# A change to a kernel

A Trainium2 kernel in Tile for eight cores. Each change is traced through the code before it is run; then its result is given, and at the end why.

## The inputs

From the reference program:

~~~python
kernel_name = 'mk_hybrid_d1_jaxref_r8_eeeca3'
~~~

The reference program's inputs, by name, type and shape, before any split over the cores:

~~~text
L0_attn_a_x: bfloat16 [4, 1024, 128]
L0_attn_a_wq: bfloat16 [128, 128]
L0_attn_a_aq: bfloat16 [16, 128]
L0_attn_a_bq: bfloat16 [128, 16]
L0_attn_a_wk: bfloat16 [128, 128]
L0_attn_a_ak: bfloat16 [16, 128]
L0_attn_a_bk: bfloat16 [128, 16]
L0_attn_a_wv: bfloat16 [128, 128]
L0_attn_a_av: bfloat16 [16, 128]
L0_attn_a_bv: bfloat16 [128, 16]
L0_attn_a_wo: bfloat16 [128, 128]
L0_attn_a_ao: bfloat16 [16, 128]
L0_attn_a_bo: bfloat16 [128, 16]
L0_attn_b_Wq: bfloat16 [128, 128]
L0_attn_b_bq: bfloat16 [128]
L0_attn_b_Wkd: bfloat16 [128, 64]
L0_attn_b_bkd: bfloat16 [64]
L0_attn_b_Wku: bfloat16 [32, 256]
L0_attn_b_bku: bfloat16 [256]
L0_attn_b_Wo: bfloat16 [128, 128]
L0_attn_b_bo: bfloat16 [128]
L0_ffn_router_w: bfloat16 [8, 128]
L0_ffn_w1: bfloat16 [8, 512, 128]
L0_ffn_w2: bfloat16 [8, 128, 512]
~~~

## The kernel

This version passes the check below.

~~~python
import math
import ml_dtypes
import numpy as np
import concourse.bass as bass
from concourse import mybir
BF = mybir.dt.bfloat16
F32 = mybir.dt.float32
U32 = mybir.dt.uint32
ACT = mybir.ActivationFunctionType
ALU = mybir.AluOpType
ET = mybir.EngineType
D = 128
H = 16
EPS = 1e-5
SCALE = 1.0 / math.sqrt(8.0)
KB = 1024
LOW, HIGH = 1e-20, 1e30
def input_shard_spec():
    return {"L0_attn_a_x": (("core_a", "core_b"), None, None)}
class Lane:
    def __init__(self):
        self.q = []
        self.due = 0.0
class Side:
    def __init__(self):
        self.lanes = [Lane(), Lane()]
        self.now = 0.0
    def add(self, gen, lane=0):
        ln = self.lanes[lane]
        if not ln.q:
            ln.due = self.now
        ln.q.append(gen)
    def step(self, lane=0):
        ln = self.lanes[lane]
        while ln.q:
            try:
                ln.due = max(ln.due, self.now) + next(ln.q[0])
                return True
            except StopIteration:
                ln.q.pop(0)
        return False
    def advance(self, dt):
        self.now += dt
        for i, ln in enumerate(self.lanes):
            while ln.q and ln.due <= self.now:
                self.step(i)
    def until(self, cond):
        while not cond():
            a = self.step(0)
            b = self.step(1)
            assert a or b
    def drain(self):
        while self.step(0) or self.step(1):
            pass
def kernel(tc, ins, outs):
    nc = tc.nc
    out = outs[0]
    groups = [list(range(8))]
    bf = ml_dtypes.bfloat16
    eye = np.eye(128, dtype=bf)
    hm = np.zeros((128, 16), np.float32)
    for p in range(128):
        hm[p, p // 8] = 1.0
    kk = np.arange(128)[:, None]
    qq = np.arange(64)[None, :]
    dm = np.stack([(kk <= 2 * qq + p) for p in range(2)]).astype(bf)
    qp_np = np.stack([256.0 * np.arange(4)[None, :] + 2 * np.arange(128)[:, None] + a for a in range(2)])
    qp_d = nc.inline_tensor(qp_np.astype(np.float32), name="qp_c")
    ki_d = nc.inline_tensor(np.broadcast_to(np.arange(1024, dtype=np.float32), (128, 1024)).copy(), name="ki_c")
    eye_d = nc.inline_tensor(eye, name="eye_c")
    hm_d = nc.inline_tensor(hm, name="hm_c")
    dm_d = nc.inline_tensor(dm, name="dm_c")
    with (
        tc.sbuf_pool(name="cst", bufs=1) as cst,
        tc.sbuf_pool(name="wk", bufs=2) as wk,
        tc.sbuf_pool(name="pp", bufs=1) as pp,
        tc.psum_pool(name="ps", bufs=1) as ps,
    ):
        cnt = {"big": 0, "hp": 0, "y": 0}
        def big():
            i = cnt["big"] % 3
            cnt["big"] += 1
            return ps.tile([128, 1024], F32, name=f"big{i}", offset=i * 4 * KB)
        def hpt():
            i = cnt["hp"] % 2
            cnt["hp"] += 1
            return ps.tile([128, 1024], F32, name=f"hp{i}", offset=i * 4 * KB)
        def yt():
            i = cnt["y"] % 3
            cnt["y"] += 1
            return ps.tile([128, 2, 128], F32, name=f"y{i}", offset=(4 + i) * 2 * KB)
        def acct():
            return ps.tile([128, 2, H, 9], F32, name="acc", offset=12 * KB)
        def misc(shape, dt):
            return ps.tile(shape, dt, name="misc", offset=14 * KB)
        def pro(i, shape, dt):
            return ps.tile(shape, dt, name=f"pro{i}", offset=i * 2 * KB)
        SP, AC, PL = nc.sync, nc.scalar, nc.gpsimd
        xin = ins["L0_attn_a_x"]
        xk = cst.tile([128, 8, D], BF, name="xk")
        xv = xin[0].rearrange("(k p) d -> p k d", p=128)
        ident = cst.tile([128, 128], BF, name="ident")
        a4 = [cst.tile([64, 128], BF, name=f"a4_{i}") for i in range(2)]
        b4 = [cst.tile([128, 2, 32], BF, name=f"b4_{i}") for i in range(2)]
        w4 = cst.tile([128, 4, 128], BF, name="w4")
        hmt = cst.tile([128, 16], F32, name="hmt")
        dmt = cst.tile([128, 64], BF, name="dmt")
        xo = cst.tile([128, 4, D], BF, name="xo")
        warm = cst.tile([128, 512], BF, name="warm")
        names = ["q", "k", "v", "o"]
        for b in b4:
            nc.vector.memset(b[:], 0.0)
        nc.vector.memset(warm[:], 0.0)
        def ld(eng, dst, src):
            eng.dma_start(out=dst, in_=src)
        def ldw(eng, i):
            ld(eng, w4[:, i, :], ins[f"L0_attn_a_w{names[i]}"][:, :])
        def lda(eng, i):
            ld(eng, a4[i // 2][32 * (i % 2) : 32 * (i % 2) + 16, :], ins[f"L0_attn_a_a{names[i]}"][:, :])
        def ldb(eng, i):
            ld(eng, b4[i // 2][:, i % 2, 0:16], ins[f"L0_attn_a_b{names[i]}"][:, :])
        par_pe = nc.tensor.partition_id() % 2
        nc.scalar.preload_act_table_set("natural_log_exp_and_others")
        ld(SP, xk[:, 4:8, :], xv[:, 4:8, :])
        ld(AC, ident[:], eye_d[:, :])
        ldb(PL, 0)
        ldb(PL, 1)
        ldw(SP, 0)
        lda(AC, 0)
        ldw(SP, 1)
        lda(AC, 1)
        ld(SP, hmt[:], hm_d[:, :])
        ld(AC, xk[:, 0:4, :], xv[:, 0:4, :])
        ldb(PL, 2)
        ldb(PL, 3)
        ldw(SP, 2)
        lda(AC, 2)
        par = nc.sync.partition_id() % 2
        ld(SP, dmt[:], dm_d[bass.ds(par, 1), :, :].rearrange("a p f -> p (a f)"))
        ldw(SP, 3)
        lda(SP, 3)
        xov = xin[0].rearrange("(t p a) d -> a p t d", p=128, a=2)
        ld(SP, xo[:], xov[bass.ds(par, 1)].rearrange("a p t d -> (a p) t d"))
        qpos = cst.tile([128, 4], F32, name="qpos")
        ld(SP, qpos[:], qp_d[bass.ds(par, 1), :, :].rearrange("a p t -> p (a t)"))
        rw = cst.tile([8, 128], BF, name="rw")
        ld(SP, rw[:], ins["L0_ffn_router_w"][:, :])
        w1t = cst.tile([128, 1, 4096], BF, name="w1t")
        w2t = cst.tile([128, 4, 1024], BF, name="w2t")
        nc.sync.dma_start_transpose(out=w1t[:], in_=ins["L0_ffn_w1"][:, :, :].rearrange("e f d -> (e f) d"))
        nc.sync.dma_start_transpose(out=w2t[:], in_=ins["L0_ffn_w2"][:, :, :].rearrange("e d f -> (e d) f"))
        wqb = cst.tile([128, 128], BF, name="wqb")
        ld(SP, wqb[:], ins["L0_attn_b_Wq"][:, :])
        wkd = cst.tile([128, 64], BF, name="wkd")
        ld(SP, wkd[:], ins["L0_attn_b_Wkd"][:, :])
        wku = cst.tile([65, 256], BF, name="wku")
        ld(SP, wku[0:32, :], ins["L0_attn_b_Wku"][:, :])
        ld(SP, wku[32:64, :], ins["L0_attn_b_Wku"][:, :])
        ld(SP, wku[64:65, :], ins["L0_attn_b_bku"][None, :])
        wob = cst.tile([128, 128], BF, name="wob")
        ld(SP, wob[:], ins["L0_attn_b_Wo"][:, :])
        bqb = cst.tile([128, 1], BF, name="bqb")
        ld(SP, bqb[:], ins["L0_attn_b_bq"][:, None])
        bkb = cst.tile([128, 1], BF, name="bkb")
        ld(SP, bkb[:], ins["L0_attn_b_bku"][0:128][:, None])
        bkd = cst.tile([64, 1], BF, name="bkd")
        ld(SP, bkd[:], ins["L0_attn_b_bkd"][:, None])
        bob = cst.tile([1, 128], BF, name="bob")
        ld(SP, bob[:], ins["L0_attn_b_bo"][None, :])
        ones1 = cst.tile([1, 128], BF, name="ones1")
        mhalf = cst.tile([128, 8], F32, name="mhalf")
        econ = cst.tile([128, 2], F32, name="econ")
        iot = cst.tile([128, 8], F32, name="iot")
        bkdf = cst.tile([64, 1], F32, name="bkdf")
        ones128 = cst.tile([128, 128], BF, name="ones128")
        cxs = cst.tile([128, 4, H, 8], BF, name="cxs")
        okc = [cst.tile([128, 2], BF, name=f"okc{i}") for i in range(2)]
        bad = [cst.tile([128, 1], U32, name=f"bad{i}") for i in range(2)]
        xTs = [cst.tile([128, 256], BF, name=f"xT{i}") for i in range(2)]
        combs = [cst.tile([128, 2, 8], F32, name=f"comb{i}") for i in range(2)]
        bkbf = cst.tile([128, 1], F32, name="bkbf")
        epst = cst.tile([128, 1], F32, name="epst")
        p0 = [pp.tile([128, 4, 256], BF, name=f"p0_{i}") for i in range(4)]
        p1 = [pp.tile([128, 4, 256], BF, name=f"p1_{i}") for i in range(3)]
        p2 = [pp.tile([128, 8, 128], BF, name=f"p2_{i}") for i in range(2)]
        p3 = [pp.tile([128, 16, 128], BF, name=f"p3_{i}") for i in range(1)]
        va = [cst.tile([128, 8, H, 9], BF, name=f"va{i}") for i in range(2)]
        qm = cst.tile([128, H, 512], BF, name="qm")
        kt = [cst.tile([128, 8, 128], BF, name=f"kt{i}") for i in range(2)]
        xr = [cst.tile([128, 2, D], F32, name=f"xr{i}") for i in range(2)]
        gla = [cst.tile([64, 8, 256], BF, name=f"gla{i}") for i in range(2)]
        gl = [cst.tile([65, 4, 64, 2], BF, name=f"gl{i}") for i in range(2)]
        x3 = [cst.tile([128, 2, D], F32, name=f"x3_{i}") for i in range(2)]
        bT = [cst.tile([64, 128], BF, name=f"bT{i}") for i in range(2)]
        weff = cst.tile([128, 4, 128], BF, name="weff")
        rT = cst.tile([128, 8], BF, name="rT")
        xnT = cst.tile([128, 1024], BF, name="xnT")
        qt = cst.tile([128, 512], BF, name="qt")
        sched = tc.manual_schedule(engines={ET.PE, ET.Activation, ET.DVE, ET.Pool})
        sched.__enter__()
        nc.vector.memset(epst[:], EPS)
        nc.gpsimd.memset(va[0][:, :, :, 8:9], 1.0)
        for t in p1:
            nc.gpsimd.memset(t[:, :, 0:64], 0.0)
        for t in p3:
            nc.gpsimd.memset(t[:, :, 0:64], 0.0)
        def init_late():
            nc.gpsimd.memset(mhalf[:], -0.5)
            nc.gpsimd.memset(econ[:], math.e)
            for e in range(8):
                nc.gpsimd.memset(iot[:, e : e + 1], float(e))
            nc.gpsimd.memset(va[1][:, :, :, 8:9], 1.0)
            for g in gl:
                nc.gpsimd.memset(g[64:65], 1.0)
            nc.gpsimd.memset(ones1[:], 1.0)
            nc.gpsimd.tensor_copy(bkdf[:], bkd[:])
            nc.gpsimd.tensor_copy(bkbf[:], bkb[:])
            nc.gpsimd.memset(ones128[:], 1.0)
        lnt = []
        for g in range(2):
            lnt.append((
                cst.tile([128, 4, 6], F32, name=f"sta{g}"), cst.tile([128, 4, 2], F32, name=f"mva{g}"),
                cst.tile([128, 4], F32, name=f"rsa{g}"), cst.tile([128, 4, D], BF, name=f"xna{g}"),
            ))
        def ln_stats(g):
            st, mv, rs, xn = lnt[g]
            for t in range(4):
                nc.vector.bn_stats(st[:, t, :], xk[:, 4 * g + t, :])
                if t:
                    nc.vector.bn_aggr(mv[:, t - 1, :], st[:, t - 1, :])
                yield
            nc.vector.bn_aggr(mv[:, 3, :], st[:, 3, :])
        def ln_rstd(g):
            st, mv, rs, xn = lnt[g]
            nc.scalar.activation(rs[:], mv[:, :, 1], ACT.Ln, bias=epst[:])
            nc.scalar.activation(rs[:], rs[:], ACT.Exp, scale=-0.5)
        def ln_norm(g, t):
            st, mv, rs, xn = lnt[g]
            nc.vector.tensor_scalar(
                xn[:, t, :], xk[:, 4 * g + t, :], mv[:, t, 0:1], rs[:, t : t + 1], op0=ALU.subtract, op1=ALU.mult
            )
        def weights_a(i, pt):
            k = 32 * (i % 2)
            nc.tensor.matmul(pt, lhsT=w4[:, i, :], rhs=ident[:], start=True, stop=False)
            nc.tensor.matmul(
                pt, lhsT=a4[i // 2][k : k + 16, :], rhs=bT[i // 2][k : k + 16, :], start=False, stop=True
            )
        def q_proj(g, pt):
            nc.tensor.matmul(
                pt, lhsT=weff[:, 0, :],
                rhs=xnT[:, 512 * g : 512 * g + 512].rearrange("p (j a) -> p a j", a=2)[
                    :, bass.ds(par_pe, 1), :
                ].rearrange("p a j -> p (a j)"),
                start=True, stop=True,
            )
        def mask_q(src, h0, h1, half):
            for h in range(h0, h1):
                nc.vector.tensor_scalar(
                    qm[:, h, 256 * half : 256 * half + 256], src, hmt[:, h : h + 1], None, op0=ALU.mult
                )
        def mask_pool(src, h0, h1, half):
            nc.gpsimd.tensor_tensor(
                qm[:, h0:h1, 256 * half : 256 * half + 256],
                src.unsqueeze(1).to_broadcast([128, h1 - h0, 256]),
                hmt[:, h0:h1].unsqueeze(2).to_broadcast([128, h1 - h0, 256]), op=ALU.mult,
            )
        def v_proj(g, pt):
            for k in range(4):
                nc.tensor.matmul(
                    pt[:, k, :], lhsT=xnT[:, 128 * (4 * g + k) : 128 * (4 * g + k) + 128], rhs=weff[:, 2, :],
                    start=True, stop=True,
                )
        def b_t(i, pt):
            nc.tensor.matmul(pt, lhsT=b4[i][:].rearrange("p a b -> p (a b)"), rhs=ident[:], start=True, stop=True)
        wm = pro(6, [128, 512], F32)
        def warmup(n):
            for i in range(n):
                nc.tensor.matmul(wm[:, 0:128], lhsT=warm[:, 0:128], rhs=warm[:, 0:128], start=True, stop=True)
        warmup(28)
        list(ln_stats(1))
        ln_rstd(1)
        bps = pro(0, [64, 128], F32)
        b_t(0, bps[:])
        nc.scalar.mul(bT[0][:], bps[:], 1.0 / 16.0)
        wps = [pro(i, [128, 128], F32) for i in (1, 2, 3)]
        for i in range(2):
            weights_a(i, wps[i][:])
        nc.scalar.copy(weff[:, 0, :], wps[0][:])
        nc.scalar.copy(weff[:, 1, :], wps[1][:])
        tp = pro(4, [128, 4, 128], BF)
        for t in range(4):
            ln_norm(1, t)
            nc.tensor.transpose(tp[:, t, :], lnt[1][3][:, t, :], ident[:])
        ls0 = ln_stats(0)
        next(ls0)
        next(ls0)
        nc.vector.tensor_copy(xnT[:, 512:1024], tp[:].rearrange("p n f -> p (n f)"))
        bps = pro(0, [64, 128], F32)
        b_t(1, bps[:])
        nc.scalar.mul(bT[1][:], bps[:], 1.0 / 16.0)
        warmup(4)
        qp = pro(5, [128, 256], F32)
        q_proj(1, qp[:])
        kp = misc([128, 512], F32)
        nc.tensor.matmul(kp[:], lhsT=weff[:, 1, :], rhs=xnT[:, 512:1024], start=True, stop=True)
        weights_a(2, wps[2][:])
        next(ls0)
        nc.vector.tensor_copy(qt[:, 256:512], qp[:])
        nc.scalar.copy(kt[0][:, 4:8, :].rearrange("p k s -> p (k s)"), kp[:])
        nc.scalar.copy(weff[:, 2, :], wps[2][:])
        list(ls0)
        ln_rstd(0)
        warmup(6)
        mask_pool(qt[:, 256:512], 12, 16, 1)
        done = set()
        def start_v():
            vp = misc([128, 4, 128], F32)
            v_proj(1, vp)
            nc.scalar.copy(va[0][:, 4:8, :, 0:8], vp[:].rearrange("p k (h d) -> p k h d", h=H))
        def startup2():
            yield 0.6
            tp = misc([128, 4, 128], BF)
            for t in range(0, 4, 2):
                ln_norm(0, t)
                ln_norm(0, t + 1)
                yield 0.8
            for t in range(4):
                nc.tensor.transpose(tp[:, t, :], lnt[0][3][:, t, :], ident[:])
            yield 0.5
            nc.vector.tensor_copy(xnT[:, 0:512], tp[:].rearrange("p n f -> p (n f)"))
            yield 0.7
            kp = misc([128, 512], F32)
            nc.tensor.matmul(kp[:], lhsT=weff[:, 1, :], rhs=xnT[:, 0:512], start=True, stop=True)
            yield 0.5
            nc.vector.tensor_copy(kt[0][:, 0:4, :].rearrange("p k s -> p (k s)"), kp[:])
            yield 0.5
            vp = misc([128, 4, 128], F32)
            v_proj(0, vp)
            yield 0.5
            nc.vector.tensor_copy(va[0][:, 0:4, :, 0:8], vp[:].rearrange("p k (h d) -> p k h d", h=H))
            done.add("kv0")
            yield 0.6
            qp = misc([128, 256], F32)
            q_proj(0, qp[:])
            yield 0.6
            nc.vector.tensor_copy(qt[:, 0:256], qp[:])
            for h in range(4, 16, 4):
                mask_pool(qt[:, 0:256], h, h + 4, 0)
            init_late()
            for h in range(0, 4, 2):
                yield 0.6
                mask_q(qt[:, 0:256], h, h + 2, 0)
            done.add("q0")
            yield 0.6
            wps = misc([128, 128], F32)
            weights_a(3, wps[:])
            yield 0.6
            nc.vector.tensor_copy(weff[:, 3, :], wps[:])
            yield 0.6
            rps = misc([128, 8], F32)
            nc.tensor.matmul(rps[:], lhsT=rw[:], rhs=ident[0:8, 0:8], start=True, stop=True)
            yield 0.6
            nc.vector.tensor_copy(rT[:], rps[:])
            yield 0.6
        pc = [0, 0, 0, 0]
        def diag_units(half):
            u = []
            for r in range(4):
                nh = (4, 4, 8, 16)[r]
                for g in range(16 // nh):
                    u.append((half, 4 * half + r, r, range(nh * g, nh * g + nh)))
            return u
        def full_units():
            return [(1, kb, None, range(4 * g, 4 * g + 4)) for g in range(4) for kb in range(4)]
        def exact(ktt, vat):
            kio = wk.tile([128, 1024], F32, name="kio", bufs=1)
            nc.sync.dma_start(out=kio[:], in_=ki_d[:, :])
            with tc.For_i(0, 4, 1) as t:
                with tc.For_i(0, 16, 1) as h:
                    sc = wk.tile([128, 1024], F32, name="xsc", bufs=1)
                    nc.vector.tensor_scalar(
                        sc[:], kio[:], qpos[:, bass.ds(t, 1)], -1e30, op0=ALU.is_gt, op1=ALU.mult
                    )
                    ql = qm[:, bass.ds(h, 1), bass.ds(t * 128, 128)].rearrange("p a n -> p (a n)")
                    for c in range(2):
                        sp = misc([128, 512], F32)
                        nc.tensor.matmul(
                            sp[:], lhsT=ql, rhs=ktt[:, 4 * c : 4 * c + 4, :].rearrange("p k s -> p (k s)"),
                            start=True, stop=True,
                        )
                        nc.vector.tensor_tensor(
                            sc[:, 512 * c : 512 * c + 512], sp[:], sc[:, 512 * c : 512 * c + 512], op=ALU.add
                        )
                    m = wk.tile([128, 2], F32, name="xm", bufs=1)
                    nc.vector.tensor_reduce(m[:, 0:1], sc[:], axis=mybir.AxisListType.X, op=ALU.max)
                    nc.vector.tensor_scalar(m[:, 0:1], m[:, 0:1], -SCALE, None, op0=ALU.mult)
                    pr = wk.tile([128, 1024], BF, name="xp", bufs=1)
                    nc.scalar.activation(
                        pr[:], sc[:], ACT.Exp, scale=SCALE, bias=m[:, 0:1], accum_out=m[:, 1:2]
                    )
                    tp = misc([128, 8, 128], BF)
                    for k in range(8):
                        nc.tensor.transpose(tp[:, k, :], pr[:, 128 * k : 128 * k + 128], ident[:])
                    prT = wk.tile([128, 8, 128], BF, name="xpT", bufs=1)
                    nc.vector.tensor_copy(prT[:], tp[:])
                    op = misc([128, 8], F32)
                    for k in range(8):
                        nc.tensor.matmul(
                            op[:], lhsT=prT[:, k, :],
                            rhs=vat[:, k, bass.ds(h, 1), 0:8].rearrange("p a d -> p (a d)"),
                            start=(k == 0), stop=(k == 7),
                        )
                    nc.vector.reciprocal(m[:, 1:2], m[:, 1:2])
                    nc.vector.tensor_scalar(
                        cxs[:, bass.ds(t, 1), bass.ds(h, 1), :].rearrange("p a b d -> p (a b d)"), op[:],
                        m[:, 1:2], None, op0=ALU.mult,
                    )
        def fill(pt, n):
            for i in range(n):
                nc.tensor.matmul(pt[:, 0:128], lhsT=warm[:, 0:128], rhs=warm[:, 0:128], start=True, stop=True)
        def attention(ktt, vat, side, after, before):
            units = diag_units(1) + full_units() + diag_units(0)
            n_u = len(units)
            sps, pts, accs = {}, {}, {}
            def views(u, sp):
                half, kb, r, heads = u
                nh = len(heads)
                if r == 1:
                    v = sp[:].rearrange("p (b f) -> p b f", b=2)[:, :, 0:384].rearrange("p b (j n) -> p b j n", j=2)
                    return v, (lambda j: v[:, j // 2, j % 2, :])
                v = sp[:].rearrange("p (j n) -> p j n", j=nh)
                return v, (lambda j: v[:, j, :])
            def scores(i):
                half, kb, r, heads = units[i]
                n = 256 if r is None else 256 - 64 * r
                before(i, units[i])
                sp = sps[i] = big()
                _, sv = views(units[i], sp)
                hi = 256 * half + 256
                for j, h in enumerate(heads):
                    nc.tensor.matmul(sv(j), lhsT=ktt[:, kb, :], rhs=qm[:, h, hi - n : hi], start=True, stop=True)
            def softexp(i):
                half, kb, r, heads = units[i]
                nh = len(heads)
                sp = sps.pop(i)
                v, _ = views(units[i], sp)
                ty = r or 0
                pool = (p0, p1, p2, p3)[ty]
                pt = pts[i] = pool[pc[ty] % len(pool)]
                pc[ty] += 1
                if ty == 1:
                    o = pt[:, :, 64:256].rearrange("p (b j) n -> p b j n", b=2)
                    dg = pt[:, :, 64:128]
                elif ty == 3:
                    o = pt[:, :, 64:128]
                    dg = o
                else:
                    o = pt[:]
                    dg = pt[:, :, 0:64]
                nc.scalar.activation(o, v, ACT.Exp, scale=SCALE)
                if r is not None:
                    nc.vector.tensor_tensor(
                        dg, dg, dmt[:].unsqueeze(1).to_broadcast([128, nh, 64]), op=ALU.mult
                    )
            def av(i):
                half, kb, r, heads = units[i]
                pt = pts.pop(i)
                last = i + 1 == n_u or units[i + 1][0] != half
                first = half not in accs
                if first:
                    accs[half] = acct()
                acc = accs[half]
                for j, h in enumerate(heads):
                    if (r or 0) < 2:
                        blocks = [(0, pt[:, j, 0:128]), (1, pt[:, j, 128:256])]
                    else:
                        blocks = [(1, pt[:, j, :])]
                    for t, ap in blocks:
                        nc.tensor.matmul(
                            acc[:, t, h, :], lhsT=ap, rhs=vat[:, kb, h, :],
                            start=first, stop=last, skip_group_check=True,
                        )
                        first = False
                if last:
                    after(half, acc)
            scores(0)
            scores(1)
            for i in range(n_u):
                dt = 0.24 if units[i][2] == 1 else 0.3
                softexp(i)
                side.advance(dt)
                if i + 2 < n_u:
                    scores(i + 2)
                side.advance(dt)
                if i >= 1:
                    av(i - 1)
                if i == n_u - 2:
                    fill(big(), 14)
                side.advance(dt)
            av(n_u - 1)
        def post_attn(n, half, acc, wo_ap, res, bias):
            rc = wk.tile([128, 2, H, 1], F32, name="rc")
            nc.vector.reciprocal(rc[:], acc[:, :, :, 8:9])
            cx = wk.tile([128, 2, H, 8], BF, name="cx")
            nc.vector.tensor_tensor(
                cx[:], acc[:, :, :, 0:8], rc[:].to_broadcast([128, 2, H, 8]), op=ALU.mult
            )
            ok = wk.tile([128, 2, H, 1], F32, name="ok")
            nc.vector.tensor_scalar(ok[:], acc[:, :, :, 8:9], HIGH, None, op0=ALU.is_le)
            nc.vector.scalar_tensor_tensor(
                ok[:], acc[:, :, :, 8:9], LOW, ok[:], op0=ALU.is_ge, op1=ALU.mult
            )
            side.add(range_check(n, half, ok), 1)
            return project(half, cx[:], wo_ap, res, bias)
        def range_check(n, half, ok):
            yield 0.9
            with nc.allow_low_precision("zeros and ones"):
                nc.vector.tensor_reduce(
                    okc[n][:, half : half + 1], ok[:].rearrange("p t h o -> p (t h o)"), axis=mybir.AxisListType.X,
                    op=ALU.min,
                )
            yield 0.7
            if half == 0:
                fp = yt()
                nc.tensor.matmul(fp[:, 0, 0:2], lhsT=ones128[:], rhs=okc[n][:], start=True, stop=True)
                yield 0.4
                nc.vector.tensor_scalar(
                    bad[n][:], fp[:, 0, 0:1], fp[:, 0, 1:2], 255.5, op0=ALU.add, op1=ALU.is_lt
                )
                yield 0.2
        def project(half, cx, wo_ap, res, bias):
            yield 0.9
            tp = misc([128, 2, 128], BF)
            for t in range(2):
                nc.tensor.transpose(tp[:, t, :], cx[:, t].rearrange("p h d -> p (h d)"), ident[:])
            yield 0.4
            cT = wk.tile([128, 2, 128], BF, name="cT")
            nc.vector.tensor_copy(cT[:], tp[:])
            yield 0.4
            yp = misc([128, 2, 128], F32)
            for t in range(2):
                if bias is not None:
                    nc.tensor.matmul(yp[:, t, :], lhsT=ones1[:], rhs=bias, start=True, stop=False)
                nc.tensor.matmul(yp[:, t, :], lhsT=cT[:, t, :], rhs=wo_ap, start=bias is None, stop=True)
            yield 0.4
            nc.vector.tensor_tensor(xr[half][:], yp[:], res, op=ALU.add)
            yield 0.5
        def ln_T(xt, dst, tag):
            st = wk.tile([128, 2, 6], F32, name=f"st{tag}")
            mv = wk.tile([128, 2, 2], F32, name=f"mv{tag}")
            rs = wk.tile([128, 2], F32, name=f"rs{tag}")
            xn = wk.tile([128, 2, D], BF, name=f"xn{tag}")
            for t in range(2):
                nc.vector.bn_stats(st[:, t, :], xt[:, t, :])
            for t in range(2):
                nc.vector.bn_aggr(mv[:, t, :], st[:, t, :])
            nc.vector.tensor_scalar(rs[:], mv[:, :, 1], EPS, None, op0=ALU.add)
            nc.gpsimd.tensor_tensor(rs[:], rs[:], mhalf[:, 0:2], op=ALU.pow)
            yield 2.0
            for t in range(2):
                nc.vector.tensor_scalar(
                    xn[:, t, :], xt[:, t, :], mv[:, t, 0:1], rs[:, t : t + 1], op0=ALU.subtract, op1=ALU.mult
                )
            yield 0.75
            tp = misc([128, 2, 128], BF)
            for t in range(2):
                nc.tensor.transpose(tp[:, t, :], xn[:, t, :], ident[:])
            yield 0.4
            nc.vector.tensor_copy(dst, tp[:].rearrange("p n f -> p (n f)"))
            yield 0.4
        def pre_moe(half, box):
            xT, comb = xTs[half], combs[half]
            yield from ln_T(xr[half], xT[:], "m")
            box.append((xT,))
            lp = misc([128, 2, 8], F32)
            for t in range(2):
                nc.tensor.matmul(lp[:, t, :], lhsT=xT[:, 128 * t : 128 * t + 128], rhs=rT[:], start=True, stop=True)
            yield 0.35
            mx = wk.tile([128, 2, 8], F32, name="mx")
            ix = wk.tile([128, 2, 8], U32, name="ix")
            dd = wk.tile([128, 2], F32, name="dd")
            ed = wk.tile([128, 2], F32, name="ed")
            for t in range(2):
                nc.vector.max(mx[:, t, :], lp[:, t, :])
            nc.vector.tensor_tensor(dd[:], mx[:, :, 1], mx[:, :, 0], op=ALU.subtract)
            nc.gpsimd.tensor_tensor(ed[:], econ[:], dd[:], op=ALU.pow)
            for t in range(2):
                nc.vector.max_index(ix[:, t, :], mx[:, t, :], lp[:, t, :])
            side.add(gates(mx, ix, ed, comb, box), 1)
            yield 0.1
        def gates(mx, ix, ed, comb, box):
            yield 0.7
            ixf = wk.tile([128, 2, 8], F32, name="ixf")
            nc.vector.tensor_copy(ixf[:], ix[:])
            o1 = wk.tile([128, 2, 8], F32, name="o1")
            oh = wk.tile([128, 2, 8], F32, name="oh")
            ib = iot[:].unsqueeze(1).to_broadcast([128, 2, 8])
            nc.vector.tensor_tensor(o1[:], ib, ixf[:, :, 0:1].to_broadcast([128, 2, 8]), op=ALU.is_equal)
            nc.vector.tensor_tensor(oh[:], ib, ixf[:, :, 1:2].to_broadcast([128, 2, 8]), op=ALU.is_equal)
            yield 0.5
            g = wk.tile([128, 2, 2], F32, name="g")
            nc.vector.tensor_tensor(oh[:], oh[:], ed[:].unsqueeze(2).to_broadcast([128, 2, 8]), op=ALU.mult)
            nc.vector.tensor_scalar(g[:, :, 1], ed[:], 1.0, None, op0=ALU.add)
            nc.vector.tensor_tensor(o1[:], o1[:], oh[:], op=ALU.add)
            nc.vector.reciprocal(g[:, :, 0], g[:, :, 1])
            yield 0.4
            nc.vector.tensor_tensor(comb[:], o1[:], g[:, :, 0:1].to_broadcast([128, 2, 8]), op=ALU.mult)
            box.append(comb)
            yield 0.2
        def moe(n, side, at_half, again, last=None):
            hps, hts, ys = {}, {}, {}
            def mm1(g, again=False):
                half, e = 1 - g // 8, g % 8
                if not again:
                    hps[g] = hpt()
                    side.until(lambda: boxes[half])
                for c in range(4):
                    nc.tensor.matmul(
                        hps[g][:, 256 * c : 256 * c + 256],
                        lhsT=w1t[:, 0, 512 * e + 128 * c : 512 * e + 128 * c + 128],
                        rhs=xTs[half][:], start=True, stop=True,
                    )
            def mm2(g):
                half, e = 1 - g // 8, g % 8
                hT = hts.pop(g)
                y = ys[g] = yt()
                for t in range(2):
                    if t:
                        side.advance(0.2)
                    for c in range(4):
                        nc.tensor.matmul(
                            y[:, t, :], lhsT=hT[:, c, 128 * t : 128 * t + 128], rhs=w2t[:, c, 128 * e : 128 * e + 128],
                            start=(c == 0), stop=(c == 3),
                        )
            def half_again():
                for g in range(8):
                    hT = hts[g] = wk.tile([128, 4, 256], BF, name="hT", bufs=3)
                    for c2 in range(2):
                        hp = misc([128, 512], F32)
                        for c in range(2):
                            f0 = 512 * g + 256 * c2 + 128 * c
                            nc.tensor.matmul(
                                hp[:, 256 * c : 256 * c + 256], lhsT=w1t[:, 0, f0 : f0 + 128], rhs=xTs[1][:],
                                start=True, stop=True,
                            )
                        nc.scalar.activation(
                            hT[:, 2 * c2 : 2 * c2 + 2, :], hp[:].rearrange("p (c n) -> p c n", c=2), ACT.Gelu
                        )
                    mm2(g)
                    combine(g)
            def combine(g):
                half, e = 1 - g // 8, g % 8
                y = ys.pop(g)
                side.until(lambda: len(boxes[half]) > 1)
                comb = combs[half]
                for t in range(2):
                    dst = xr[half][:, t, :]
                    if e == 7:
                        dst = x3[half][:, t, :] if last is None else last[half][t][:]
                    nc.vector.scalar_tensor_tensor(
                        dst, y[:, t, :], comb[:, t, e : e + 1], xr[half][:, t, :], op0=ALU.mult, op1=ALU.add
                    )
            mm1(0)
            mm1(1)
            fill(yt().rearrange("p a b -> p (a b)"), 4)
            for g in range(16):
                hp = hps.pop(g)
                hT = hts[g] = wk.tile([128, 4, 256], BF, name="hT", bufs=3)
                nc.scalar.activation(hT[:], hp[:].rearrange("p (c n) -> p c n", c=4), ACT.Gelu)
                side.advance(0.2)
                if g + 2 < 16:
                    mm1(g + 2)
                side.advance(0.3)
                if g - 1 in ys:
                    combine(g - 1)
                side.advance(0.1)
                mm2(g)
                side.advance(0.2)
                if g == 7:
                    combine(7)
                    side.drain()
                    flag = nc.values_load(bad[n][0:1, 0:1], min_val=0, max_val=1)
                    with tc.If(flag != 0):
                        again()
                        half_again()
                        mm1(8, again=True)
                        mm1(9, again=True)
                    at_half()
            if last is None:
                nc.scalar.preload_act_table_set("exp_and_others")
            combine(15)
        pair_v = nc.vector.partition_id() // 2
        side = Side()
        state = {"masks": 0, "kv": 0}
        def latent(half):
            x3T = wk.tile([128, 256], BF, name="x3T")
            yield from ln_T(x3[half], x3T[:], "b")
            lp = misc([64, 256], F32)
            nc.tensor.matmul(lp[:], lhsT=wkd[:], rhs=x3T[:], start=True, stop=True)
            yield 0.35
            gm = wk.tile([64, 256], BF, name="gm")
            qtb = wk.tile([128, 256], BF, name="qtb")
            def exchange():
                nc.scalar.activation(gm[:], lp[:], ACT.Gelu, bias=bkdf[:])
                cm = tc.collective(replica_groups=groups, shared_outs=[gla[half][:]], sems=1)
                cc = cm.__enter__()
                (recv,) = cc.sems
                n = cc.remote_dma_broadcast_einops(gla[half][:], gm[:], remote_sem=recv, repeat="R p f -> S p R f")
                cc.wait_inc(recv, n, acquire=[gla[half][:]])
                cm.__exit__(None, None, None)
            def kv():
                nc.vector.tensor_copy(
                    gl[half][0:64].rearrange("p k s a -> p a k s"),
                    gla[half][:].rearrange("p (c a) (k s) -> p c a k s", a=2, s=64)[
                        :, bass.ds(pair_v, 1)
                    ].rearrange("p c a k s -> p (c a) k s"),
                )
                yield 0.5
                kps = misc([128, 512], F32)
                nc.tensor.matmul(
                    kps[:], lhsT=wku[0:64, 0:128], rhs=gl[half][0:64].rearrange("p k s a -> p (k s a)"),
                    start=True, stop=True,
                )
                yield 0.4
                dst = kt[1][:, 4 * half : 4 * half + 4, :].rearrange("p k s -> p (k s)")
                if half:
                    nc.scalar.activation(dst, kps[:], ACT.Identity, bias=bkbf[:])
                else:
                    nc.vector.tensor_scalar(dst, kps[:], bkbf[:, 0:1], None, op0=ALU.add)
                yield 0.8
                vps = misc([128, 4, 128], F32)
                for k in range(4):
                    nc.tensor.matmul(
                        vps[:, k, :], lhsT=gl[half][:, k].rearrange("p s a -> p (s a)"), rhs=wku[:, 128:256],
                        start=True, stop=True,
                    )
                yield 0.5
                nc.vector.tensor_copy(
                    va[1][:, 4 * half : 4 * half + 4, :, 0:8], vps[:].rearrange("p k (h d) -> p k h d", h=H)
                )
                state["kv"] += 1
                yield 0.6
            def queries():
                qps = misc([128, 256], F32)
                nc.tensor.matmul(qps[:], lhsT=wqb[:], rhs=x3T[:], start=True, stop=True)
                yield 0.4
                nc.vector.tensor_scalar(qtb[:], qps[:], bqb[:, 0:1], None, op0=ALU.add)
                mask_pool(qtb[:], 12, 16, half)
                side.add(masks(half, qtb), 1)
                yield 0.1
            exchange()
            if half:
                yield 0.3
                yield from queries()
                yield 1.2
                yield from kv()
            else:
                yield 2.9
                yield from kv()
                yield from queries()
        def masks(half, qtb):
            for h in range(0, 12, 2):
                yield 0.4
                mask_q(qtb[:], h, h + 2, half)
                state["masks"] += 2
        om = [[cst.tile([128, 128], BF, name=f"om{i}{t}") for t in range(2)] for i in range(2)]
        ob = [[cst.tile([128, 8, 128], BF, name=f"ob{i}{t}") for t in range(2)] for i in range(2)]
        ov = out.rearrange("c (t p a) d -> t p c (a d)", p=128, a=2)
        def output(half):
            cm = tc.collective(replica_groups=groups, shared_outs=[ob[half][t][:] for t in range(2)], sems=2)
            cc = cm.__enter__()
            for t in range(2):
                n = cc.remote_dma_broadcast_einops(
                    ob[half][t][:], om[half][t][:], remote_sem=cc.sems[t], repeat="R p f -> S p R f"
                )
            for t in range(2):
                cc.wait_inc(cc.sems[t], n, acquire=[ob[half][t][:]])
            cm.__exit__(None, None, None)
            yield 0.5
            for t in range(2):
                eng = nc.scalar if half == 0 and t else nc.sync
                eng.dma_start(
                    out=ov[2 * half + t], in_=ob[half][t][:].rearrange("p (c a) d -> p c (a d)", a=2)
                )
            yield 0.5
        side.add(startup2())
        boxes = [[], []]
        def after_a(half, acc):
            side.add(post_attn(0, half, acc, weff[:, 3, :], xo[:, 2 * half : 2 * half + 2, :], None))
            side.add(pre_moe(half, boxes[half]))
        def before_a(i, unit):
            half, kb, r, heads = unit
            if i < 3:
                mask_q(qt[:, 256:512], 4 * i, 4 * i + 4, 1)
            if i == 2:
                start_v()
            if half == 1 and r is None:
                side.until(lambda: "kv0" in done)
            if half == 0:
                side.until(lambda: "q0" in done)
        attention(kt[0], va[0], side, after_a, before_a)
        def again_a():
            exact(kt[0], va[0])
            for half in range(2):
                cx = cxs[:, 2 * half : 2 * half + 2]
                side.add(project(half, cx, weff[:, 3, :], xo[:, 2 * half : 2 * half + 2, :], None))
                side.add(pre_moe(half, []))
            side.drain()
        moe(0, side, lambda: side.add(latent(1)), again_a)
        side.until(lambda: state["masks"] >= 4)
        side.add(latent(0))
        boxes = [[], []]
        def after_b(half, acc):
            side.add(post_attn(1, half, acc, wob[:], x3[half][:], bob[:]))
            side.add(pre_moe(half, boxes[half]))
        def before_b(i, unit):
            half, kb, r, heads = unit
            side.until(lambda: state["masks"] >= 12 * (1 - half) + min(heads[-1] + 1, 12))
            side.until(lambda: state["kv"] >= (2 if half == 0 or r is None else 1))
        attention(kt[1], va[1], side, after_b, before_b)
        def again_b():
            exact(kt[1], va[1])
            for half in range(2):
                cx = cxs[:, 2 * half : 2 * half + 2]
                side.add(project(half, cx, wob[:], x3[half][:], bob[:]))
                side.add(pre_moe(half, []))
            side.drain()
        moe(1, side, lambda: side.add(output(1)), again_b, om)
        side.drain()
        side.add(output(0))
        side.drain()
        sched.__exit__(None, None, None)
~~~

## The check

Each version is built for the chip and then run in the instruction-level simulator with its race detector on. The run must end, and the outputs must be finite and agree with the reference within bounds. A version can fail by a data race, a semaphore race, a deadlock, NaN or inf, wrong values, a read of memory that it has not written, or a refusal by the build. The simulator fills memory that was never written with NaN and refuses most reads of bytes that still belong to an earlier tile. Tile gives a tile its slot at its first write; tiles of one tag take their slots in the order in which the code first writes them, while other ready work may be reordered; a deadlock over slots is found when the kernel is built.

## Change 1, to the kernel above

~~~diff
--- before.py
+++ after.py
@@ -175,7 +175,9 @@
         ones128 = cst.tile([128, 128], BF, name="ones128")
         cxs = cst.tile([128, 4, H, 8], BF, name="cxs")
         okc = [cst.tile([128, 2], BF, name=f"okc{i}") for i in range(2)]
-        bad = [cst.tile([128, 1], U32, name=f"bad{i}") for i in range(2)]
+        bad = cst.tile([128, 2], BF, name="bad")
+        bads = cst.tile([128, 8, 2], BF, name="bads")
+        redo_u = cst.tile([1, 1], U32, name="redo_u")
         xTs = [cst.tile([128, 256], BF, name=f"xT{i}") for i in range(2)]
         combs = [cst.tile([128, 2, 8], F32, name=f"comb{i}") for i in range(2)]
         bkbf = cst.tile([128, 1], F32, name="bkbf")
@@ -525,8 +527,10 @@
                 nc.tensor.matmul(fp[:, 0, 0:2], lhsT=ones128[:], rhs=okc[n][:], start=True, stop=True)
                 yield 0.4
                 nc.vector.tensor_scalar(
-                    bad[n][:], fp[:, 0, 0:1], fp[:, 0, 1:2], 255.5, op0=ALU.add, op1=ALU.is_lt
-                )
+                    bad[:, n : n + 1], fp[:, 0, 0:1], fp[:, 0, 1:2], 255.5, op0=ALU.add, op1=ALU.is_lt
+                )
+                if n:
+                    done.add("checked")
                 yield 0.2
         def project(half, cx, wo_ap, res, bias):
             yield 0.9
@@ -607,13 +611,20 @@
             nc.vector.tensor_tensor(comb[:], o1[:], g[:, :, 0:1].to_broadcast([128, 2, 8]), op=ALU.mult)
             box.append(comb)
             yield 0.2
-        def moe(n, side, at_half, again, last=None):
+        def add_expert(y, half, e, last):
+            for t in range(2):
+                dst = xr[half][:, t, :]
+                if e == 7:
+                    dst = x3[half][:, t, :] if last is None else last[half][t][:]
+                nc.vector.scalar_tensor_tensor(
+                    dst, y[:, t, :], combs[half][:, t, e : e + 1], xr[half][:, t, :], op0=ALU.mult, op1=ALU.add
+                )
+        def moe(side, at_half, last=None):
             hps, hts, ys = {}, {}, {}
-            def mm1(g, again=False):
+            def mm1(g):
                 half, e = 1 - g // 8, g % 8
-                if not again:
-                    hps[g] = hpt()
-                    side.until(lambda: boxes[half])
+                hps[g] = hpt()
+                side.until(lambda: boxes[half])
                 for c in range(4):
                     nc.tensor.matmul(
                         hps[g][:, 256 * c : 256 * c + 256],
@@ -632,34 +643,11 @@
                             y[:, t, :], lhsT=hT[:, c, 128 * t : 128 * t + 128], rhs=w2t[:, c, 128 * e : 128 * e + 128],
                             start=(c == 0), stop=(c == 3),
                         )
-            def half_again():
-                for g in range(8):
-                    hT = hts[g] = wk.tile([128, 4, 256], BF, name="hT", bufs=3)
-                    for c2 in range(2):
-                        hp = misc([128, 512], F32)
-                        for c in range(2):
-                            f0 = 512 * g + 256 * c2 + 128 * c
-                            nc.tensor.matmul(
-                                hp[:, 256 * c : 256 * c + 256], lhsT=w1t[:, 0, f0 : f0 + 128], rhs=xTs[1][:],
-                                start=True, stop=True,
-                            )
-                        nc.scalar.activation(
-                            hT[:, 2 * c2 : 2 * c2 + 2, :], hp[:].rearrange("p (c n) -> p c n", c=2), ACT.Gelu
-                        )
-                    mm2(g)
-                    combine(g)
             def combine(g):
                 half, e = 1 - g // 8, g % 8
                 y = ys.pop(g)
                 side.until(lambda: len(boxes[half]) > 1)
-                comb = combs[half]
-                for t in range(2):
-                    dst = xr[half][:, t, :]
-                    if e == 7:
-                        dst = x3[half][:, t, :] if last is None else last[half][t][:]
-                    nc.vector.scalar_tensor_tensor(
-                        dst, y[:, t, :], comb[:, t, e : e + 1], xr[half][:, t, :], op0=ALU.mult, op1=ALU.add
-                    )
+                add_expert(y, half, e, last)
             mm1(0)
             mm1(1)
             fill(yt().rearrange("p a b -> p (a b)"), 4)
@@ -677,14 +665,6 @@
                 mm2(g)
                 side.advance(0.2)
                 if g == 7:
-                    combine(7)
-                    side.drain()
-                    flag = nc.values_load(bad[n][0:1, 0:1], min_val=0, max_val=1)
-                    with tc.If(flag != 0):
-                        again()
-                        half_again()
-                        mm1(8, again=True)
-                        mm1(9, again=True)
                     at_half()
             if last is None:
                 nc.scalar.preload_act_table_set("exp_and_others")
@@ -766,9 +746,15 @@
         om = [[cst.tile([128, 128], BF, name=f"om{i}{t}") for t in range(2)] for i in range(2)]
         ob = [[cst.tile([128, 8, 128], BF, name=f"ob{i}{t}") for t in range(2)] for i in range(2)]
         ov = out.rearrange("c (t p a) d -> t p c (a d)", p=128, a=2)
-        def output(half):
-            cm = tc.collective(replica_groups=groups, shared_outs=[ob[half][t][:] for t in range(2)], sems=2)
+        def output(half, flags=False):
+            if flags:
+                side.until(lambda: "checked" in done)
+            outs_ = [ob[half][t][:] for t in range(2)] + ([bads[:]] if flags else [])
+            cm = tc.collective(replica_groups=groups, shared_outs=outs_, sems=len(outs_))
             cc = cm.__enter__()
+            if flags:
+                n = cc.remote_dma_broadcast_einops(bads[:], bad[:], remote_sem=cc.sems[2], repeat="R p f -> S p R f")
+                cc.wait_inc(cc.sems[2], n, acquire=[bads[:]])
             for t in range(2):
                 n = cc.remote_dma_broadcast_einops(
                     ob[half][t][:], om[half][t][:], remote_sem=cc.sems[t], repeat="R p f -> S p R f"
@@ -783,6 +769,53 @@
                     out=ov[2 * half + t], in_=ob[half][t][:].rearrange("p (c a) d -> p c (a d)", a=2)
                 )
             yield 0.5
+            if flags:
+                nc.vector.tensor_reduce(
+                    redo_u[:], bads[0:1].rearrange("p r n -> p (r n)"), axis=mybir.AxisListType.X, op=ALU.max
+                )
+        def redo():
+            def experts(half, last):
+                for e in range(8):
+                    hT = wk.tile([128, 4, 256], BF, name="hT", bufs=3)
+                    for c2 in range(2):
+                        hp = misc([128, 512], F32)
+                        for c in range(2):
+                            f0 = 512 * e + 256 * c2 + 128 * c
+                            nc.tensor.matmul(
+                                hp[:, 256 * c : 256 * c + 256], lhsT=w1t[:, 0, f0 : f0 + 128], rhs=xTs[half][:],
+                                start=True, stop=True,
+                            )
+                        nc.scalar.activation(
+                            hT[:, 2 * c2 : 2 * c2 + 2, :], hp[:].rearrange("p (c n) -> p c n", c=2), ACT.Gelu
+                        )
+                    y = yt()
+                    for t in range(2):
+                        for c in range(4):
+                            nc.tensor.matmul(
+                                y[:, t, :], lhsT=hT[:, c, 128 * t : 128 * t + 128],
+                                rhs=w2t[:, c, 128 * e : 128 * e + 128], start=(c == 0), stop=(c == 3),
+                            )
+                    add_expert(y, half, e, last)
+            for half in range(2):
+                mask_pool(qt[:, 256 * half : 256 * half + 256], 0, 16, half)
+            for n in range(2):
+                exact(kt[n], va[n])
+                for half in range(2):
+                    cx = cxs[:, 2 * half : 2 * half + 2]
+                    if n:
+                        side.add(project(half, cx, wob[:], x3[half][:], bob[:]))
+                    else:
+                        side.add(project(half, cx, weff[:, 3, :], xo[:, 2 * half : 2 * half + 2, :], None))
+                    side.add(pre_moe(half, []))
+                    side.drain()
+                    experts(half, om if n else None)
+                if n == 0:
+                    for half in range(2):
+                        side.add(latent(half))
+                        side.drain()
+            for half in range(2):
+                side.add(output(half))
+                side.drain()
         side.add(startup2())
         boxes = [[], []]
         def after_a(half, acc):
@@ -799,14 +832,7 @@
             if half == 0:
                 side.until(lambda: "q0" in done)
         attention(kt[0], va[0], side, after_a, before_a)
-        def again_a():
-            exact(kt[0], va[0])
-            for half in range(2):
-                cx = cxs[:, 2 * half : 2 * half + 2]
-                side.add(project(half, cx, weff[:, 3, :], xo[:, 2 * half : 2 * half + 2, :], None))
-                side.add(pre_moe(half, []))
-            side.drain()
-        moe(0, side, lambda: side.add(latent(1)), again_a)
+        moe(side, lambda: side.add(latent(1)))
         side.until(lambda: state["masks"] >= 4)
         side.add(latent(0))
         boxes = [[], []]
@@ -818,15 +844,11 @@
             side.until(lambda: state["masks"] >= 12 * (1 - half) + min(heads[-1] + 1, 12))
             side.until(lambda: state["kv"] >= (2 if half == 0 or r is None else 1))
         attention(kt[1], va[1], side, after_b, before_b)
-        def again_b():
-            exact(kt[1], va[1])
-            for half in range(2):
-                cx = cxs[:, 2 * half : 2 * half + 2]
-                side.add(project(half, cx, wob[:], x3[half][:], bob[:]))
-                side.add(pre_moe(half, []))
-            side.drain()
-        moe(1, side, lambda: side.add(output(1)), again_b, om)
+        moe(side, lambda: side.add(output(1, True)), om)
         side.drain()
         side.add(output(0))
         side.drain()
+        flag = nc.values_load(redo_u[0:1, 0:1], min_val=0, max_val=1)
+        with tc.If(flag != 0):
+            redo()
         sched.__exit__(None, None, None)
~~~

### Trace

1. The hunks in order.
 - Tiles: `bad` becomes one BF [128, 2], `bads` BF [128, 8, 2] receives it from eight cores, and `redo_u` U32 [1, 1] is new.
 - `range_check`: writes column `bad[:, n : n + 1]`, and for n = 1 adds "checked" to `done`.
 - `add_expert`: the body of `combine`, lifted out; touches `xr`, `x3`, `combs`, `last`.
 - `moe`: loses `n`, `again`, `half_again`. At g == 7 it loses `combine(7)`, `side.drain()`, the flag load and the If; only `at_half()` stays.
 - `output`: gains `flags`, a third semaphore, a broadcast of `bad`, and a reduce into `redo_u`.
 - `redo`: recomputes both layers with `misc`, `yt`, tag `hT`, and collectives inside an If.
 - Call sites: `moe(side, ...)` twice; one flag load and one `tc.If` at the end.

2. New tiles. `bad` is 4 bytes a partition, `bads` 32, `redo_u` 4, against two removed tiles of 4 each: about 32 bytes of growth. The `tensor_scalar` reads fp32 PSUM on VectorE and writes 0 or 1 as bf16 to SBUF, which is legal. Both columns are written (n = 0 in the first layer, n = 1 in the second) before a broadcast that waits for "checked". The repeat pattern maps [128, 2] to [128, 8, 2], matching `bads`.

3. `add_expert`. The old `comb = combs[half]` and the new `combs[half][:, t, e : e + 1]` name the same bytes. `x3`, `xr` and `combs` are defined before it. The arithmetic per expert is unchanged, and `last[half][t][:]` is still om. No difference arises here.

4. `side.until` inside `output`. That call runs within a generator being stepped on lane 0; if "checked" were absent, `self.step(0)` would call `next` on a generator already executing. When is "checked" added? `range_check(1, 0, ok)` enters lane 1 when the last `av` runs, because `post_attn` is a plain function that issues and returns `project`. Its yields are 0.9, 0.7 and 0.4, some 2 us plus rounding. `output(1, True)` is added after eight trips of 1.0 us each. The condition then holds at once, so the nested step is not entered.

5. The removed block at g == 7. What went with it? `combine(7)` was the writer of expert 7 of half 1: in `add_expert`, e == 7 gives `dst = x3[half][:, t, :]`, or `om[1][t]` in the second layer. In the old text this stood before `at_half()`. Now `combine(7)` comes only from `if g - 1 in ys: combine(g - 1)` in trip g = 8. The question is whether the generator that `at_half()` adds can issue its reads before that.

6. Trip 7 by hand: activation, `advance(0.2)`, `mm1(9)`, `advance(0.3)`, `combine(6)`, `advance(0.1)`, `mm2(7)` (with an inner 0.2), `advance(0.2)`, then `at_half()` adds `latent(1)`. Trip 8: activation for g = 8, `side.advance(0.2)`, `mm1(10)`, `side.advance(0.3)`, then `combine(7)`. So two advances come between the addition and the write of `x3[1]`.

7. Is lane 0 free by then? Take the last `av` of the first attention as time 0; advances land at offsets 0.2, 0.5, 0.6, 0.8 and 1.0 of each trip. `project` for half 0 steps at 0.2 (due 1.1), 1.2 (1.6), 1.6 (2.0), 2.0 (2.4), 2.5 (3.0). At 3.0 it ends, and the same `step` enters `pre_moe`: due 5.0. Then 5.0 (5.75), 5.8 (6.2), 6.2 (6.6). In trip 6 `mm1(8)` runs `side.until(lambda: boxes[0])`, which forces the step that appends to the box: due 6.95. The next step is at 7.2 (due 7.3), and at 7.5 the generator ends. A rounding slip of one advance shifts these by at most 0.3, and a `StopIteration` moves straight on to the next generator in the same call.

8. Thus at time 8.0, when `latent(1)` is added, the queue is empty and `ln.due = self.now`. `side.advance(0.2)` of trip 8 finds due 8.0 <= 8.2 and steps it. The first step of `latent(1)` is `ln_T(x3[1], x3T[:], "b")`, which issues `nc.vector.bn_stats(st[:, t, :], xt[:, t, :])` for t = 0 and 1, both over `x3[1]`. Then come `bn_aggr`, the EPS add and the pow, up to `yield 2.0`.

9. Has anything written `x3[1]` by then? Its writers are `add_expert` with e == 7, half 1, `last is None`, and the first of these is `combine(7)` at 8.5. No memset touches `x3`. Might the scheduler move the later write ahead? `tc.manual_schedule(engines={ET.PE, ET.Activation, ET.DVE, ET.Pool})` is open, and both instructions are on VectorE in code order; a later write behind an earlier read is also a dependence the other way. The Trainium skill describes VectorE's queue as strict FIFO, so the read is issued first. `bn_stats` therefore reads bytes that no instruction has written.

10. Was the removed `side.drain()` needed for anything else? It kept lanes clear around the If, whose body is gone from here. The second layer repeats the missing write: `output(1, True)` broadcasts `om[1][0]` and `om[1][1]` at its first step, before trip 8 has written them. That fault comes later than `x3[1]`.

11. `output` with flags. Its third semaphore carries only `bads`, with its own wait and acquire. `redo_u` is reduced after that acquire, over partition 0, 16 elements, BF to U32 by max. Whether the builder asks for a low-precision permission on this output is not in the printed lines.

12. `redo`. The flag is a maximum over all eight cores' columns, so each core takes the same branch and the collectives inside match. First-layer masks are rebuilt with `mask_pool(..., 0, 16, half)` before `exact`; `latent` rebuilds the second layer's. Here `experts(half, ...)` finishes before `latent(half)`, so the ordering is right. How the builder treats a collective inside an If is not shown.

13. Weighing. The read of `x3[1]` by `bn_stats` before its first writer is certain on any data, because it is fixed by the order in which the generators run. The read of `om[1]` in layer two is the same fault later. NaN would follow from it, but the read of unwritten memory comes first. A build refusal over the If with collectives or the integer reduce is possible, though no printed line supports it. The forecast is a failure by a read of memory never written, at `ln_T(x3[1])` in the first layer.

Verdict before the run: it reads memory that it has not written, or goes out of bounds (chance of passing: 4 in 100).

### Result

The version read memory that it had not written, or went out of bounds.

~~~text
concourse.bass_interp.WorkerFailure: Worker process crashed during simulation: 1 (exit code 1), 2 (exit code 1), 3 (exit code 1), 4 (exit code 1), 5 (exit code 1), 6 (exit code 1), 7 (exit code 1), 8 (exit code 1)
Worker 1 raised RuntimeError: Attempt to read data for sbuf tensor x3_1_209 (id: 69) accessed memory that's uninitialized
(The other workers' errors are in this exception's `raised`, and on stderr.)
~~~

## Trying a fix

Steps 5 to 9 found it: `x3_1_209` in the message is `x3[1]`, read by `bn_stats` in `latent(1)` before `combine(7)` writes it. The repair must write expert 7 before `at_half()` adds its generator; that also writes `om[1]` before `output(1, True)`, the slip of step 10.

~~~diff
--- before.py
+++ after.py
@@ -666,4 +666,5 @@
                 side.advance(0.2)
                 if g == 7:
+                    combine(7)
                     at_half()
             if last is None:
~~~

`combine(7)` pops `ys[7]` right after `mm2(7)` fills it, so both layers have their half-1 result before the generator exists, and trip 8 finds no entry to combine twice. No tile is added. The build already got through to simulation. What remains open is what the first fault hid: the third semaphore, the reduce into `redo_u`, and the counts announced by collectives inside the final `tc.If`. These weigh less than the closed fault. Chance of passing: 73 in 100.

The patched version passed the check.

The run confirms that `combine(7)` ahead of `at_half()` closes the read, and the patched version, not run on a chip, passes the check. The patch cures the order itself and adds none beyond it. It gives up the failing version's placement of expert 7's sum behind `mm1(10)`. Calling `at_half()` in trip 8, after `combine(g - 1)`, would keep that placement. The pass does not show that the arm with `redo()` ran.

## Why change 1 failed

The rule comes from the code and the message: program order makes a read with no earlier writer, and Tile can order a read only after a write already issued.

A chip would be harmed: the Trainium skill calls VectorE strict FIFO, so `bn_stats` would take stale bytes into the LayerNorm (not run). The passing kernel was protected by `combine(7)` standing before `at_half()`.

The trace in hindsight. Steps 5 and 6 decided it: the removed `combine(7)` and the two advances before its new place. Steps 8 and 9 followed it to the tile.

Step 7 is false in its end: "The next step is at 7.2 (due 7.3), and at 7.5 the generator ends". With due 6.95, the advance that closes trip 6 reaches 7.0 and steps it (due 7.1), so it ends at 7.2. Its step at 1.6 is also misplaced: at 1.5 the `side.until` in `combine(0)`, which still waits for the gates of half 1, forces that step of `project`, with the same due of 2.0. The queue is empty at 8.0 either way.

Step 10's second fault, the early broadcast of `om[1]`, was not reached by the failing run and is absent from the patched version, where `combine(7)` precedes `at_half()` in both layers.

Steps 11 and 12 left open the reduce into `redo_u` and collectives inside the If. The patched version keeps both and passes, so the build accepts them.

To carry over. When a block that looks like a rare fallback is removed, list the ordinary work inside it (here `combine(7)`) and check that callbacks left behind, such as `at_half()`, still run after the writes they read.
